# A change to a kernel

A Trainium2 kernel in Tile for eight cores. Each change is traced through the code before it is run; then its result is given, and at the end why.

## The inputs

From the reference program:

~~~python
kernel_name = 'mk_adaln_d1_jaxref_r8_96b43c'
~~~

The reference program's inputs, by name, type and shape, before any split over the cores:

~~~text
L0_attn_x: bfloat16 [4, 512, 128]
L0_attn_W_qkv: bfloat16 [4, 128, 3072]
L0_attn_W_r: bfloat16 [4, 128, 1024]
L0_attn_W_o: bfloat16 [4, 1024, 128]
L0_attn_u: bfloat16 [16, 64]
L0_attn_v: bfloat16 [16, 64]
L0_attn_ln1_g: bfloat16 [4, 128]
L0_attn_ln1_b: bfloat16 [4, 128]
L0_attn_W_ff1: bfloat16 [4, 128, 512]
L0_attn_b_ff1: bfloat16 [4, 512]
L0_attn_W_ff2: bfloat16 [4, 512, 128]
L0_attn_b_ff2: bfloat16 [4, 128]
L0_attn_ln2_g: bfloat16 [4, 128]
L0_attn_ln2_b: bfloat16 [4, 128]
L0_ffn_W1: bfloat16 [8, 128, 512]
L0_ffn_b1: bfloat16 [8, 512]
L0_ffn_W2: bfloat16 [8, 512, 128]
L0_ffn_b2: bfloat16 [8, 128]
L0_ffn_gate_W: bfloat16 [128, 8]
L0_ffn_shared_W: bfloat16 [128, 128]
L0_ffn_shared_b: bfloat16 [128]
L0_ffn_gamma: bfloat16 [128]
L0_ffn_beta: bfloat16 [128]
L0_c: bfloat16 [4, 128]
L0_wmod: bfloat16 [128, 768]
~~~

## The kernel

This version passes the check below.

~~~python
import numpy as np
import concourse.bass as bass
from concourse import mybir
BF = mybir.dt.bfloat16
F32 = mybir.dt.float32
AF = mybir.ActivationFunctionType
ALU = mybir.AluOpType
AX = mybir.AxisListType
N_LAYERS, N_HEADS, D, DH, DF = 4, 16, 128, 64, 512
B, S, E = 4, 512, 8
def input_shard_spec():
    return {}
def _pos_encoding_t():
    pos = np.arange(S - 1, -1, -1, dtype=np.float32)
    freq = (1.0 / 10000.0 ** (np.arange(0, D, 2, dtype=np.float32) / D)).astype(np.float32)
    ang = pos[:, None] * freq[None, :]
    return np.ascontiguousarray(np.concatenate([np.sin(ang), np.cos(ang)], axis=-1).T.astype(np.float32))
def _true_max_path(tc, ins, out, rT_dram, ident_dram):
    nc = tc.nc
    g = {k: v for k, v in ins.items()}
    with (
        tc.sbuf_pool(name="s_const", bufs=1) as cp,
        tc.sbuf_pool(name="s_state", bufs=1) as st,
        tc.sbuf_pool(name="s_work", bufs=1) as wk,
        tc.psum_pool(name="s_ps", bufs=1) as ps,
    ):
        ident = cp.tile([128, 128], BF, name="s_ident")
        nc.gpsimd.dma_start(out=ident[:], in_=ident_dram[:, :])
        rT = cp.tile([128, S], BF, name="s_rT")
        nc.gpsimd.dma_start(out=rT[:], in_=rT_dram[:, :])
        ones = cp.tile([1, 128], BF, name="s_ones")
        nc.vector.memset(ones[:], 1.0)
        mhalf = cp.tile([128, 1], F32, name="s_mhalf")
        nc.vector.memset(mhalf[:], -0.5)
        big = ps.tile([128, 512], F32, name="s_big")
        big2 = ps.tile([128, 512], F32, name="s_big2")
        tp = ps.tile([128, 512], BF, name="s_tp")
        def load(name, shape, src, dtype=BF):
            t = wk.tile(shape, dtype, name=name, tag=name)
            nc.sync.dma_start(out=t[:], in_=src)
            return t
        def rows(name, src_row, n=D):
            return load(name, [128, n], src_row.partition_broadcast(128))
        def normalize(dst, src):
            stt = wk.tile([128, 6], F32, name="s_bn", tag="s_bn")
            mv = wk.tile([128, 2], F32, name="s_mv", tag="s_mv")
            nc.vector.bn_stats(stt[:], src)
            nc.vector.bn_aggr(mv[:], stt[:])
            rs = wk.tile([128, 1], F32, name="s_rs", tag="s_rs")
            nc.gpsimd.tensor_scalar(rs[:], mv[:, 1:2], 1e-5, None, op0=ALU.add)
            nc.gpsimd.tensor_tensor(rs[:], rs[:], mhalf[:], op=ALU.pow)
            nc.vector.tensor_scalar(dst, src, mv[:, 0:1], rs[:], op0=ALU.subtract, op1=ALU.mult)
        def mul_add(t, m, a):
            nc.vector.tensor_tensor(t, t, m, op=ALU.mult)
            nc.vector.tensor_tensor(t, t, a, op=ALU.add)
        x = st.tile([128, 4, D], F32, name="s_x")
        h = st.tile([128, 4, D], F32, name="s_h")
        acc = st.tile([128, 4, D], F32, name="s_acc")
        hT = st.tile([128, S], BF, name="s_hT")
        mod = st.tile([128, 6, D], F32, name="s_mod")
        comb = st.tile([128, 4, E], F32, name="s_comb")
        def transpose_tokens(src):
            hb = wk.tile([128, 4, D], BF, name="s_hb", tag="s_hb")
            nc.vector.tensor_copy(hb[:], src)
            for t in range(4):
                nc.tensor.transpose(tp[:, t * 128:(t + 1) * 128], hb[:, t, :], ident[:])
            nc.vector.tensor_copy(hT[:], tp[:])
        with tc.For_i(0, B, 1) as b:
            xb = load("s_xb", [128, 4, D], g["L0_attn_x"][bass.ds(b, 1), :, :].rearrange("o (t p) d -> p (o t) d", p=128))
            nc.vector.tensor_copy(x[:], xb[:])
            c = load("s_c", [128, 1], g["L0_c"][bass.ds(b, 1), :].rearrange("o d -> d o"))
            th = wk.tile([128, 1], F32, name="s_th", tag="s_th")
            nc.scalar.activation(th[:], c[:], AF.Tanh, scale=0.5)
            nc.vector.tensor_scalar(th[:], th[:], 1.0, 0.5, op0=ALU.add, op1=ALU.mult)
            cb = wk.tile([128, 128], F32, name="s_cb", tag="s_cb")
            nc.vector.tensor_scalar(th[:], th[:], c[:], None, op0=ALU.mult)
            nc.vector.tensor_copy(cb[:], th[:].to_broadcast([128, 128]))
            wmb = load("s_wmb", [128, 6 * D], g["L0_wmod"][:, :])
            wm = wk.tile([128, 6 * D], F32, name="s_wm", tag="s_wm")
            nc.vector.tensor_copy(wm[:], wmb[:])
            for i in range(2):
                nc.tensor.matmul(big[:, 0:384], cb[:], wm[:, i * 384:(i + 1) * 384], start=True, stop=True)
                nc.vector.tensor_copy(mod[:, 3 * i:3 * i + 3, :], big[:, 0:384].rearrange("p (a d) -> p a d", a=3))
            for i in (1, 4):
                nc.vector.tensor_scalar(mod[:, i, :], mod[:, i, :], 1.0, None, op0=ALU.add)
            for i in (2, 5):
                sg = wk.tile([128, D], F32, name="s_sg", tag="s_sg")
                ab = wk.tile([128, D], F32, name="s_ab", tag="s_ab")
                nc.vector.tensor_scalar(sg[:], mod[:, i, :], 0.0, 2.0, op0=ALU.is_ge, op1=ALU.mult)
                nc.vector.tensor_scalar(sg[:], sg[:], -1.0, None, op0=ALU.add)
                nc.vector.tensor_scalar(ab[:], mod[:, i, :], -1.0, None, op0=ALU.mult)
                nc.vector.tensor_tensor(ab[:], ab[:], mod[:, i, :], op=ALU.max)
                nc.vector.tensor_scalar(ab[:], ab[:], 0.25, None, op0=ALU.max)
                nc.vector.tensor_tensor(mod[:, i, :], ab[:], sg[:], op=ALU.mult)
            for t in range(4):
                normalize(h[:, t, :], x[:, t, :])
                mul_add(h[:, t, :], mod[:, 1, :], mod[:, 0, :])
            with tc.For_i(0, N_LAYERS, 1) as l:
                transpose_tokens(h[:])
                nc.vector.memset(acc[:], 0.0)
                with tc.For_i(0, N_HEADS, 1) as hd:
                    wqkv = wk.tile([128, 3, DH], BF, name="s_wqkv", tag="s_wqkv")
                    for j in range(3):
                        nc.sync.dma_start(out=wqkv[:, j, :], in_=g["L0_attn_W_qkv"][bass.ds(l, 1), :, bass.ds(hd * DH + j * N_HEADS * DH, DH)].rearrange("o d f -> d (o f)"))
                    wr = load("s_wr", [128, DH], g["L0_attn_W_r"][bass.ds(l, 1), :, bass.ds(hd * DH, DH)].rearrange("o d f -> d (o f)"))
                    wo = load("s_wo", [DH, D], g["L0_attn_W_o"][bass.ds(l, 1), bass.ds(hd * DH, DH), :].rearrange("o f d -> f (o d)"))
                    u = load("s_u", [DH, 1], g["L0_attn_u"][bass.ds(hd, 1), :].rearrange("o f -> f o"))
                    v = load("s_v", [DH, 1], g["L0_attn_v"][bass.ds(hd, 1), :].rearrange("o f -> f o"))
                    vmu = wk.tile([DH, 1], BF, name="s_vmu", tag="s_vmu")
                    nc.vector.tensor_tensor(vmu[:], v[:], u[:], op=ALU.subtract)
                    qT = wk.tile([DH, S], BF, name="s_qT", tag="s_qT")
                    kT = wk.tile([DH, S], BF, name="s_kT", tag="s_kT")
                    krT = wk.tile([DH, S], BF, name="s_krT", tag="s_krT")
                    crow = wk.tile([1, S], BF, name="s_crow", tag="s_crow")
                    vt = wk.tile([128, 4, DH], BF, name="s_vt", tag="s_vt")
                    nc.tensor.matmul(big[0:DH, :], wqkv[:, 0, :], hT[:], start=True, stop=True)
                    nc.vector.tensor_scalar(qT[:], big[0:DH, :], u[:], None, op0=ALU.add)
                    nc.tensor.matmul(big[0:DH, :], wr[:], rT[:], start=True, stop=True)
                    nc.vector.tensor_copy(krT[:], big[0:DH, :])
                    nc.tensor.matmul(big[0:DH, :], wr[:], rT[:], start=True, stop=False)
                    nc.tensor.matmul(big[0:DH, :], wqkv[:, 1, :], hT[:], start=False, stop=True)
                    nc.vector.tensor_copy(kT[:], big[0:DH, :])
                    nc.tensor.matmul(big[0:1, :], vmu[:], krT[:], start=True, stop=True)
                    nc.vector.tensor_copy(crow[:], big[0:1, :])
                    for t in range(4):
                        nc.tensor.matmul(big[:, t * DH:(t + 1) * DH], hT[:, t * 128:(t + 1) * 128], wqkv[:, 2, :], start=True, stop=True)
                    nc.vector.tensor_copy(vt[:], big[:, 0:4 * DH].rearrange("p (t f) -> p t f", t=4))
                    for t in range(4):
                        nc.tensor.matmul(big[:], qT[:, t * 128:(t + 1) * 128], kT[:], start=True, stop=False)
                        nc.tensor.matmul(big[:], ones[:], crow[:], start=False, stop=True)
                        m = wk.tile([128, 1], F32, name="s_m", tag="s_m")
                        nc.vector.reduce_max(m[:], big[:], axis=AX.X)
                        nc.vector.tensor_scalar(m[:], m[:], -0.125, None, op0=ALU.mult)
                        p = wk.tile([128, S], BF, name="s_p", tag="s_p")
                        lsum = wk.tile([128, 1], F32, name="s_l", tag="s_l")
                        nc.scalar.activation(p[:], big[:], AF.Exp, bias=m[:], scale=0.125, accum_out=lsum[:])
                        for k in range(4):
                            nc.tensor.transpose(tp[:, k * 128:(k + 1) * 128], p[:, k * 128:(k + 1) * 128], ident[:])
                        pT = wk.tile([128, S], BF, name="s_pT", tag="s_pT")
                        nc.vector.tensor_copy(pT[:], tp[:])
                        for k in range(4):
                            nc.tensor.matmul(big2[:, 0:DH], pT[:, k * 128:(k + 1) * 128], vt[:, k, :], start=(k == 0), stop=(k == 3))
                        nc.vector.reciprocal(lsum[:], lsum[:])
                        o = wk.tile([128, DH], BF, name="s_o", tag="s_o")
                        nc.vector.tensor_scalar(o[:], big2[:, 0:DH], lsum[:], None, op0=ALU.mult)
                        nc.tensor.transpose(tp[0:DH, 0:128], o[:], ident[:])
                        oT = wk.tile([DH, 128], BF, name="s_oT", tag="s_oT")
                        nc.vector.tensor_copy(oT[:], tp[0:DH, 0:128])
                        nc.tensor.matmul(big2[:, 0:D], oT[:], wo[:], start=True, stop=True)
                        nc.vector.tensor_tensor(acc[:, t, :], acc[:, t, :], big2[:, 0:D], op=ALU.add)
                def lrow(nm, src, n=D):
                    return rows(nm, g[src][bass.ds(l, 1), :].rearrange("o d -> (o d)"), n)
                g1, b1 = lrow("s_g1", "L0_attn_ln1_g"), lrow("s_b1", "L0_attn_ln1_b")
                g2, b2 = lrow("s_g2", "L0_attn_ln2_g"), lrow("s_b2", "L0_attn_ln2_b")
                bf2 = lrow("s_bf2", "L0_attn_b_ff2")
                bf1 = load("s_bf1", [128, 4], g["L0_attn_b_ff1"][bass.ds(l, 1), :].rearrange("o (c p) -> p (o c)", p=128))
                w1 = load("s_w1", [128, DF], g["L0_attn_W_ff1"][bass.ds(l, 1), :, :].rearrange("o d f -> d (o f)"))
                w2 = load("s_w2", [128, 4, D], g["L0_attn_W_ff2"][bass.ds(l, 1), :, :].rearrange("o (c p) d -> p (o c) d", p=128))
                for t in range(4):
                    nc.vector.tensor_tensor(h[:, t, :], h[:, t, :], acc[:, t, :], op=ALU.add)
                    normalize(acc[:, t, :], h[:, t, :])
                    mul_add(acc[:, t, :], g1[:], b1[:])
                transpose_tokens(acc[:])
                ffT = wk.tile([128, 4, S], BF, name="s_ffT", tag="s_ffT")
                for j in range(4):
                    nc.tensor.matmul(big[:], w1[:, j * 128:(j + 1) * 128], hT[:], start=True, stop=True)
                    nc.vector.tensor_scalar(ffT[:, j, :], big[:], bf1[:, j:j + 1], 0.0, op0=ALU.add, op1=ALU.max)
                for t in range(4):
                    for j in range(4):
                        nc.tensor.matmul(big2[:, 0:D], ffT[:, j, t * 128:(t + 1) * 128], w2[:, j, :], start=(j == 0), stop=(j == 3))
                    nc.vector.tensor_tensor(acc[:, t, :], big2[:, 0:D], bf2[:], op=ALU.add)
                    normalize(h[:, t, :], acc[:, t, :])
                    mul_add(h[:, t, :], g2[:], b2[:])
            for t in range(4):
                nc.vector.tensor_tensor(h[:, t, :], h[:, t, :], mod[:, 2, :], op=ALU.mult)
                nc.vector.tensor_tensor(x[:, t, :], x[:, t, :], h[:, t, :], op=ALU.add)
                normalize(h[:, t, :], x[:, t, :])
                mul_add(h[:, t, :], mod[:, 4, :], mod[:, 3, :])
            transpose_tokens(h[:])
            gwb = load("s_gwb", [128, E], g["L0_ffn_gate_W"][:, :])
            gw = wk.tile([128, E], F32, name="s_gw", tag="s_gw")
            nc.vector.tensor_copy(gw[:], gwb[:])
            ident32 = wk.tile([128, 128], F32, name="s_ident32", tag="s_ident32")
            nc.vector.tensor_copy(ident32[:], ident[:])
            hT32 = wk.tile([128, S], F32, name="s_hT32", tag="s_hT32")
            for t in range(4):
                nc.tensor.transpose(big[:, t * 128:(t + 1) * 128], h[:, t, :], ident32[:])
            nc.vector.tensor_copy(hT32[:], big[:])
            sw = load("s_sw", [128, D], g["L0_ffn_shared_W"][:, :])
            sbias = rows("s_sb", g["L0_ffn_shared_b"][:])
            gam, bet = rows("s_gam", g["L0_ffn_gamma"][:]), rows("s_bet", g["L0_ffn_beta"][:])
            for t in range(4):
                nc.tensor.matmul(big2[:, 0:E], hT32[:, t * 128:(t + 1) * 128], gw[:], start=True, stop=True)
                lg = wk.tile([128, E], F32, name="s_lg", tag="s_lg")
                nc.vector.tensor_copy(lg[:], big2[:, 0:E])
                top = wk.tile([128, 8], F32, name="s_top", tag="s_top")
                nc.vector.max(top[:], lg[:])
                nc.vector.memset(top[:, 2:8], -3.0e38)
                gone = wk.tile([128, E], F32, name="s_gone", tag="s_gone")
                nc.vector.match_replace(out=gone[:], in_to_replace=top[:], in_values=lg[:], imm_value=3.0e38)
                nm = wk.tile([128, 1], F32, name="s_nm", tag="s_nm")
                nc.vector.tensor_scalar(nm[:], top[:, 0:1], -1.0, None, op0=ALU.mult)
                ex = wk.tile([128, E], F32, name="s_ex", tag="s_ex")
                nc.scalar.activation(ex[:], lg[:], AF.Exp, bias=nm[:])
                nc.vector.tensor_tensor(gone[:], gone[:], lg[:], op=ALU.not_equal)
                nc.vector.tensor_tensor(ex[:], ex[:], gone[:], op=ALU.mult)
                nc.vector.reduce_sum(nm[:], ex[:], axis=AX.X)
                nc.vector.reciprocal(nm[:], nm[:])
                nc.vector.tensor_scalar(comb[:, t, :], ex[:], nm[:], None, op0=ALU.mult)
            for t in range(4):
                nc.tensor.matmul(big2[:, 0:D], hT[:, t * 128:(t + 1) * 128], sw[:], start=True, stop=True)
                nc.vector.tensor_tensor(acc[:, t, :], big2[:, 0:D], sbias[:], op=ALU.add)
                nc.scalar.activation(acc[:, t, :], acc[:, t, :], AF.Gelu)
                nc.vector.tensor_scalar(acc[:, t, :], acc[:, t, :], 0.5, None, op0=ALU.mult)
            for e in range(E):
                w1 = load("s_w1", [128, DF], g["L0_ffn_W1"][e, :, :])
                w2 = load("s_w2", [128, 4, D], g["L0_ffn_W2"][e, :, :].rearrange("(c p) d -> p c d", p=128))
                bf1 = load("s_bf1", [128, 4], g["L0_ffn_b1"][e, :].rearrange("(c p) -> p c", p=128))
                b1f = wk.tile([128, 4], F32, name="s_b1f", tag="s_b1f")
                nc.vector.tensor_copy(b1f[:], bf1[:])
                bf2 = rows("s_bf2", g["L0_ffn_b2"][e, :])
                ffT = wk.tile([128, 4, S], BF, name="s_ffT", tag="s_ffT")
                for j in range(4):
                    nc.tensor.matmul(big[:], w1[:, j * 128:(j + 1) * 128], hT[:], start=True, stop=True)
                    nc.scalar.activation(ffT[:, j, :], big[:], AF.Gelu, bias=b1f[:, j:j + 1])
                for t in range(4):
                    for j in range(4):
                        nc.tensor.matmul(big2[:, 0:D], ffT[:, j, t * 128:(t + 1) * 128], w2[:, j, :], start=(j == 0), stop=(j == 3))
                    tmp = wk.tile([128, D], F32, name="s_tmp", tag="s_tmp")
                    nc.vector.tensor_tensor(tmp[:], big2[:, 0:D], bf2[:], op=ALU.add)
                    nc.vector.scalar_tensor_tensor(acc[:, t, :], tmp[:], comb[:, t, e:e + 1], acc[:, t, :], op0=ALU.mult, op1=ALU.add)
            ob = wk.tile([128, 4, D], BF, name="s_ob", tag="s_ob")
            for t in range(4):
                normalize(h[:, t, :], acc[:, t, :])
                mul_add(h[:, t, :], gam[:], bet[:])
                nc.vector.tensor_tensor(h[:, t, :], h[:, t, :], mod[:, 5, :], op=ALU.mult)
                nc.vector.tensor_tensor(ob[:, t, :], h[:, t, :], x[:, t, :], op=ALU.add)
            nc.gpsimd.dma_start(out=out[bass.ds(b, 1), :, :].rearrange("o (t p) d -> p (o t) d", p=128), in_=ob[:])
def kernel(tc, ins, outs):
    import ml_dtypes
    nc = tc.nc
    pid = nc.partition_id()
    rT_dram = nc.inline_tensor(_pos_encoding_t().astype(ml_dtypes.bfloat16), name="pos_t")
    ident_dram = nc.inline_tensor(np.eye(128).astype(ml_dtypes.bfloat16), name="ident")
    with tc.If(pid == 0):
        _true_max_path(tc, ins, outs[0], rT_dram, ident_dram)
~~~

## The check

Each version is built for the chip and then run in the instruction-level simulator with its race detector on. The run must end, and the outputs must be finite and agree with the reference within bounds. A version can fail by a data race, a semaphore race, a deadlock, NaN or inf, wrong values, a read of memory that it has not written, or a refusal by the build. The simulator fills memory that was never written with NaN and refuses most reads of bytes that still belong to an earlier tile. Tile gives a tile its slot at its first write; tiles of one tag take their slots in the order in which the code first writes them, while other ready work may be reordered; a deadlock over slots is found when the kernel is built.

## Change 1, to the kernel above

~~~diff
--- before.py
+++ after.py
@@ -236,11 +236,451 @@
                 nc.vector.tensor_tensor(h[:, t, :], h[:, t, :], mod[:, 5, :], op=ALU.mult)
                 nc.vector.tensor_tensor(ob[:, t, :], h[:, t, :], x[:, t, :], op=ALU.add)
             nc.gpsimd.dma_start(out=out[bass.ds(b, 1), :, :].rearrange("o (t p) d -> p (o t) d", p=128), in_=ob[:])
+def _fast_path(tc, ins, out, rT_dram, ident_dram, pid):
+    nc = tc.nc
+    G, J, T = 4, 2, 64
+    PE_, DVE, ACT, POOL = nc.tensor, nc.vector, nc.scalar, nc.gpsimd
+    groups = [list(range(8))]
+    ET = mybir.EngineType
+    with (
+        tc.sbuf_pool(name="const", bufs=1) as cp,
+        tc.sbuf_pool(name="xch", bufs=1) as xp,
+        tc.sbuf_pool(name="qk", bufs=3) as qp,
+        tc.sbuf_pool(name="prob", bufs=4) as pp,
+        tc.sbuf_pool(name="work", bufs=4) as wk,
+        tc.psum_pool(name="psS", bufs=2) as psS,
+        tc.psum_pool(name="psV", bufs=2) as psV,
+        tc.psum_pool(name="psM", bufs=2) as psM,
+    ):
+        x = cp.tile([128, 2, D], BF, name="x")
+        for p in range(2):
+            for j in range(J):
+                (nc.sync, nc.scalar)[j].dma_start(out=x[j * 64:j * 64 + 64, p, :], in_=ins["L0_attn_x"][2 * p + j, bass.ds(pid * T, T), :])
+        NR = 4 + 2 + 16 + 16 + 32
+        rowt = cp.tile([NR, 128], BF, name="rowt")
+        o = 0
+        col = {}
+        def row_load(key, src, n, eng):
+            nonlocal o
+            eng.dma_start(out=rowt[o:o + n, :], in_=src)
+            col[key] = o
+            o += n
+        row_load("c", ins["L0_c"][:, :], 4, nc.sync)
+        ident = cp.tile([128, 128], BF, name="ident")
+        nc.scalar.dma_start(out=ident[:], in_=ident_dram[:, :])
+        row_load("u", ins["L0_attn_u"].flatten().rearrange("(r f) -> r f", f=128)[bass.ds(pid, 1), :], 1, nc.scalar)
+        row_load("v", ins["L0_attn_v"].flatten().rearrange("(r f) -> r f", f=128)[bass.ds(pid, 1), :], 1, nc.scalar)
+        wmod = cp.tile([128, 6, D], BF, name="wmod")
+        nc.sync.dma_start(out=wmod[:], in_=ins["L0_wmod"].rearrange("c (i d) -> c i d", i=6))
+        row_load("g1", ins["L0_attn_ln1_g"][:, :], 4, nc.gpsimd)
+        row_load("b1", ins["L0_attn_ln1_b"][:, :], 4, nc.gpsimd)
+        row_load("g2", ins["L0_attn_ln2_g"][:, :], 4, nc.gpsimd)
+        row_load("b2", ins["L0_attn_ln2_b"][:, :], 4, nc.gpsimd)
+        row_load("bf1", ins["L0_attn_b_ff1"].rearrange("l (c p) -> (l c) p", p=128), 16, nc.gpsimd)
+        row_load("mb1", ins["L0_ffn_b1"].rearrange("e (c p) -> (e c) p", p=128), 32, nc.gpsimd)
+        wqkv = cp.tile([128, N_LAYERS, 3, 128], BF, name="wqkv")
+        for j in range(3):
+            nc.sync.dma_start(out=wqkv[:, :, j, :], in_=ins["L0_attn_W_qkv"][:, :, bass.ds(pid * 128 + j * 1024, 128)].rearrange("l d f -> d l f"))
+        wr = cp.tile([128, N_LAYERS, 128], BF, name="wr")
+        nc.scalar.dma_start(out=wr[:], in_=ins["L0_attn_W_r"][:, :, bass.ds(pid * 128, 128)].rearrange("l d f -> d l f"))
+        rT = cp.tile([128, S], BF, name="rT")
+        nc.scalar.dma_start(out=rT[:], in_=rT_dram[:, :])
+        wo = cp.tile([128, N_LAYERS, 8, 128], BF, name="wo")
+        w1 = cp.tile([128, N_LAYERS, DF], BF, name="w1")
+        w2 = cp.tile([128, N_LAYERS, 4, D], BF, name="w2")
+        nc.sync.dma_start(out=wo[:, 0], in_=ins["L0_attn_W_o"][0].rearrange("(r f) d -> f r d", r=8))
+        nc.sync.dma_start(out=w1[:], in_=ins["L0_attn_W_ff1"].rearrange("l d f -> d l f"))
+        nc.sync.dma_start(out=w2[:], in_=ins["L0_attn_W_ff2"].rearrange("l (c p) d -> p l c d", p=128))
+        bf2 = cp.tile([128, N_LAYERS, D], BF, name="bf2")
+        nc.sync.dma_start(out=bf2[:], in_=ins["L0_attn_b_ff2"].flatten().partition_broadcast(128).rearrange("p (l d) -> p l d", l=N_LAYERS))
+        for l in range(1, N_LAYERS):
+            nc.sync.dma_start(out=wo[:, l], in_=ins["L0_attn_W_o"][l].rearrange("(r f) d -> f r d", r=8))
+        rowsb = cp.tile([128, 5, D], BF, name="rowsb")
+        for i, src in enumerate((ins["L0_attn_ln2_g"][3, :], ins["L0_attn_ln2_b"][3, :], ins["L0_ffn_gamma"][:], ins["L0_ffn_beta"][:], ins["L0_ffn_shared_b"][:])):
+            nc.sync.dma_start(out=rowsb[:, i, :], in_=src.partition_broadcast(128))
+        gw = cp.tile([128, E], BF, name="gw")
+        nc.sync.dma_start(out=gw[:], in_=ins["L0_ffn_gate_W"][:, :])
+        sw = cp.tile([128, D], BF, name="sw")
+        nc.sync.dma_start(out=sw[:], in_=ins["L0_ffn_shared_W"][:, :])
+        b2b = cp.tile([128, E, D], BF, name="b2b")
+        nc.sync.dma_start(out=b2b[:], in_=ins["L0_ffn_b2"].flatten().partition_broadcast(128).rearrange("p (e d) -> p e d", e=E))
+        mw1 = cp.tile([128, E, DF], BF, name="mw1")
+        mw2 = cp.tile([128, E, 4, D], BF, name="mw2")
+        for hf in range(2):
+            es = slice(hf * 4, hf * 4 + 4)
+            nc.sync.dma_start(out=mw1[:, es], in_=ins["L0_ffn_W1"][es].rearrange("e d f -> d e f"))
+            nc.sync.dma_start(out=mw2[:, es], in_=ins["L0_ffn_W2"][es].rearrange("e (c p) d -> p e c d", p=128))
+        LG = [(l, b) for l in range(N_LAYERS) for b in range(B)]
+        hown = {s: xp.tile([128, 3 * T], BF, name=f"hown{s[0]}_{s[1]}") for s in LG}
+        hall = {s: xp.tile([128, 8, T], BF, name=f"hall{s[0]}_{s[1]}") for s in LG}
+        vecT = {s: xp.tile([128, 8, T], BF, name=f"vecT{s[0]}_{s[1]}") for s in LG}
+        vrec = {s: xp.tile([128, 10, T], BF, name=f"vrec{s[0]}_{s[1]}") for s in LG}
+        fin = xp.tile([128, 2 * D], BF, name="fin")
+        fall = xp.tile([128, 8, 2 * D], BF, name="fall")
+        shared = [t for s in LG for t in (hall[s][:], vrec[s][:, 1:9, :])] + [fall[:]]
+        mhalf = cp.tile([128, 1], F32, name="mhalf")
+        avg = cp.tile([128, 128], BF, name="avg")
+        ffb = [cp.tile([128, 6, T], BF, name=f"ff{i}") for i in range(4)]
+        vmu = cp.tile([128, 2], BF, name="vmu")
+        colt = cp.tile([128, NR], F32, name="colt")
+        sil = cp.tile([128, B], F32, name="sil")
+        parts = [cp.tile([128, B], BF, name=f"silp{i}") for i in range(3)]
+        modT = cp.tile([128, 4, B], F32, name="modT")
+        krT = cp.tile([128, N_LAYERS, S], BF, name="krT")
+        ec = cp.tile([128, N_LAYERS, 8], F32, name="ec")
+        VP = cp.tile([128, N_LAYERS, B, 8, 65], BF, name="VP")
+        recs = cp.tile([128, N_LAYERS, B, 2, 4], F32, name="recs")
+        GG = cp.tile([128, 2, D], F32, name="GG")
+        GB = cp.tile([128, 2, D], F32, name="GB")
+        OG = cp.tile([128, 2, D], F32, name="OG")
+        OB = cp.tile([128, 2, D], F32, name="OB")
+        x1 = cp.tile([128, 2, D], F32, name="x1")
+        ident32 = cp.tile([128, 128], F32, name="ident32")
+        gw32 = cp.tile([128, E], F32, name="gw32")
+        h2T = cp.tile([128, 2, 128], BF, name="h2T")
+        h2T32 = cp.tile([128, 2, 128], F32, name="h2T32")
+        comb = cp.tile([128, 2, E], F32, name="comb")
+        acc = cp.tile([128, 2, D], F32, name="acc")
+        def cc_(key, i=0):
+            return colt[:, col[key] + i:col[key] + i + 1]
+        def misc(shape, dtype=F32):
+            return psM.tile(shape, dtype, name="misc", tag="misc")
+        def stats(src):
+            stt = wk.tile([128, 6], F32, name="bn", tag="bn")
+            mv = wk.tile([128, 2], F32, name="mv", tag="mv")
+            rs = wk.tile([128, 1], F32, name="rs", tag="rs")
+            DVE.bn_stats(stt[:], src)
+            DVE.bn_aggr(mv[:], stt[:])
+            POOL.tensor_scalar(rs[:], mv[:, 1:2], 1e-5, None, op0=ALU.add)
+            POOL.tensor_tensor(rs[:], rs[:], mhalf[:], op=ALU.pow)
+            return mv, rs
+        def scale(dst, src, st):
+            mv, rs = st
+            DVE.tensor_scalar(dst, src, mv[:, 0:1], rs[:], op0=ALU.subtract, op1=ALU.mult)
+        def normalize(dst, src):
+            scale(dst, src, stats(src))
+        with tc.collective(replica_groups=groups, shared_outs=shared, sems=2 * len(LG) + 1) as cc, \
+                tc.manual_schedule(engines={ET.PE, ET.DVE, ET.Activation, ET.Pool}):
+            sems = iter(cc.sems)
+            def gather(dst, src):
+                s = next(sems)
+                n = cc.remote_dma_broadcast_einops(dst, src, remote_sem=s, repeat="R p f -> S p R f")
+                cc.wait_inc(s, n, acquire=[dst])
+            def scatter(dst, src):
+                s = next(sems)
+                n = cc.remote_dma_broadcast_einops(dst, src, remote_sem=s, rearrange="R p S f -> S p R f")
+                cc.wait_inc(s, n, acquire=[dst])
+            POOL.memset(mhalf[:], -0.5)
+            zs = []
+            for p in range(2):
+                z = wk.tile([128, D], BF, name="z", tag="z")
+                zs.append((z, stats(x[:, p, :])))
+            for p in range(2):
+                scale(zs[p][0][:], x[:, p, :], zs[p][1])
+            DVE.memset(rowt[:, :], 0.0) if False else None
+            tps = misc([128, 1024], BF)
+            PE_.transpose(tps[:, 0:4], rowt[0:4, :], ident[0:4, 0:4])
+            DVE.tensor_copy(colt[:, 0:4], tps[:, 0:4])
+            cs = colt[:, 0:4]
+            ACT.activation(sil[:], cs, AF.Tanh, scale=0.5)
+            DVE.tensor_scalar(sil[:], sil[:], 1.0, 0.5, op0=ALU.add, op1=ALU.mult)
+            DVE.tensor_tensor(sil[:], sil[:], cs, op=ALU.mult)
+            for i in range(3):
+                DVE.tensor_copy(parts[i][:], sil[:])
+                if i < 2:
+                    DVE.tensor_tensor(sil[:], sil[:], parts[i][:], op=ALU.subtract)
+            mT = misc([128, 4, B])
+            for k, i in enumerate((0, 1, 3, 4)):
+                for a in range(3):
+                    PE_.matmul(mT[:, k, :], wmod[:, i, :], parts[a][:], start=(a == 0), stop=(a == 2))
+            DVE.tensor_copy(modT[:], mT[:])
+            for k in (1, 3):
+                DVE.tensor_scalar(modT[:, k, :], modT[:, k, :], 1.0, None, op0=ALU.add)
+            for p in range(2):
+                tp = misc([128, 1024], BF)
+                PE_.transpose(tp[:, 0:128], zs[p][0][:], ident[:])
+                for j in range(J):
+                    b = 2 * p + j
+                    DVE.tensor_scalar(hown[0, b][:, T:2 * T], tp[:, j * T:j * T + T], modT[:, 1, b:b + 1], modT[:, 0, b:b + 1], op0=ALU.mult, op1=ALU.add)
+                    gather(hall[0, b][:], hown[0, b][:, T:2 * T])
+            tps = misc([128, 1024], BF)
+            PE_.transpose(tps[:, 0:NR], rowt[:], ident[0:NR, 0:NR])
+            DVE.tensor_copy(colt[:, 4:NR], tps[:, 4:NR])
+            POOL.memset(vmu[:], 0.0)
+            POOL.memset(avg[:], 1.0 / 128)
+            for h in range(2):
+                hs = slice(h * 64, h * 64 + 64)
+                DVE.tensor_tensor(vmu[hs, h:h + 1], colt[hs, col["v"]:col["v"] + 1], colt[hs, col["u"]:col["u"] + 1], op=ALU.subtract)
+            def position_keys(l):
+                kp = misc([128, S])
+                PE_.matmul(kp[:], wr[:, l, :], rT[:], start=True, stop=True)
+                ACT.copy(krT[:, l, :], kp[:])
+                cps = misc([128, 4, 2])
+                for k in range(4):
+                    PE_.matmul(cps[:, k, :], krT[:, l, k * 128:(k + 1) * 128], vmu[:], start=True, stop=True)
+                ACT.activation(ec[:, l, :], cps[:].rearrange("p k h -> p (k h)"), AF.Exp, scale=0.125)
+                POOL.tensor_copy(VP[:, l, :, :, 64], ec[:, l, :].unsqueeze(1).to_broadcast([128, B, 8]))
+            def zero_pads(l):
+                for b in range(B):
+                    s = (l, b)
+                    POOL.memset(hown[s][:, 0:T], 0.0)
+                    POOL.memset(hown[s][:, 2 * T:3 * T], 0.0)
+                    POOL.memset(vrec[s][:, 0, :], 0.0)
+                    POOL.memset(vrec[s][:, 9, :], 0.0)
+            position_keys(0)
+            zero_pads(0)
+            for f in ffb:
+                POOL.memset(f[:, 0, :], 0.0)
+                POOL.memset(f[:, 5, :], 0.0)
+            events = []
+            def at(t, fn, *a):
+                events.append((t, len(events), fn, a))
+            PER = 5.2
+            U = PER / 4
+            live = {}
+            def proj_q(s):
+                l, b = s
+                hT = hall[s][:].rearrange("p r t -> p (r t)")
+                ps_ = misc([128, S])
+                PE_.matmul(ps_[:], wqkv[:, l, 0, :], hT, start=True, stop=True)
+                q = qp.tile([128, S], BF, name="q", tag="q")
+                ACT.activation(q[:], ps_[:], AF.Identity, bias=cc_("u"))
+                live["q", s] = q
+            def proj_k(s):
+                l, b = s
+                hT = hall[s][:].rearrange("p r t -> p (r t)")
+                ps_ = misc([128, S])
+                PE_.matmul(ps_[:], wqkv[:, l, 1, :], hT, start=True, stop=True)
+                k = qp.tile([128, S], BF, name="k", tag="k")
+                DVE.tensor_tensor(k[:], ps_[:], krT[:, l, :], op=ALU.add)
+                live["k", s] = k
+            def proj_v(s):
+                l, b = s
+                hT = hall[s][:].rearrange("p r t -> p (r t)")
+                ps_ = misc([128, 8, 64])
+                for k in range(4):
+                    PE_.matmul(ps_[:, 2 * k:2 * k + 2, :], hT[:, k * 128:(k + 1) * 128], wqkv[:, l, 2, :], start=True, stop=True)
+                DVE.tensor_tensor(VP[:, l, b, :, 0:64], ps_[:], ec[:, l, :].unsqueeze(2).to_broadcast([128, 8, 64]), op=ALU.mult)
+            def score(s, u):
+                qh, kp = u // 2, u % 2
+                q, k = live["q", s], live["k", s]
+                sT = psS.tile([128, 2, 2, 256], F32, name="sT", tag="sT")
+                for i in range(2):
+                    kt = 2 * kp + i
+                    for h in range(2):
+                        hs = slice(h * 64, h * 64 + 64)
+                        PE_.matmul(sT[:, h, i, :], k[hs, kt * 128:(kt + 1) * 128], q[hs, qh * 256:qh * 256 + 256], start=(i == 0), stop=(i == 1), skip_group_check=True)
+                live["s", s, u] = sT
+            def expo(s, u):
+                p = pp.tile([128, 2, 2, 256], BF, name="p", tag="p")
+                ACT.activation(p[:], live.pop(("s", s, u))[:], AF.Exp, scale=0.125)
+                live["p", s, u] = p
+            def weigh(s, u):
+                l, b = s
+                qh, kp = u // 2, u % 2
+                if kp == 0:
+                    live["pv", s, qh] = psV.tile([128, 2, 2, 65], F32, name="pv", tag="pv")
+                pv, p = live["pv", s, qh], live.pop(("p", s, u))
+                for i in range(2):
+                    for t in range(2):
+                        for h in range(2):
+                            PE_.matmul(pv[:, t, h, :], p[:, h, i, t * 128:(t + 1) * 128], VP[:, l, b, 2 * (2 * kp + i) + h, :],
+                                       start=(u % 2 == 0 and i == 0 and t == 0 and h == 0), stop=(kp == 1 and i == 1), skip_group_check=True)
+            def norm(s, qh):
+                l, b = s
+                pv = live.pop(("pv", s, qh))
+                vec = wk.tile([128, 2, 2, 64], BF, name="vec", tag="vec")
+                rc = recs[:, l, b, qh, :]
+                DVE.reciprocal(rc, pv[:, :, :, 64].rearrange("p t h -> p (t h)"))
+                DVE.tensor_tensor(vec[:].rearrange("p t h f -> p (t h) f"), pv[:, :, :, 0:64].rearrange("p t h f -> p (t h) f"), rc.unsqueeze(2).to_broadcast([128, 4, 64]), op=ALU.mult)
+                live["vec", s, qh] = vec
+            def vec_t(s, qh):
+                vec = live.pop(("vec", s, qh))
+                tp = misc([128, 1024], BF)
+                for t in range(2):
+                    PE_.transpose(tp[:, t * 128:(t + 1) * 128], vec[:, t].rearrange("p h f -> p (h f)"), ident[:])
+                DVE.tensor_copy(vecT[s][:].rearrange("p r t -> p (r t)")[:, qh * 256:qh * 256 + 256], tp[:, 0:256])
+                if qh == 1:
+                    scatter(vrec[s][:, 1:9, :], vecT[s][:])
+            def out_proj(s):
+                l, b = s
+                e = b % 2
+                y = misc([128, D])
+                vr = vrec[s][:].rearrange("p r t -> p (r t)")
+                PE_.matmul(y[:], hown[s][:, (1 - e) * T:(1 - e) * T + 128], ident[:], start=True, stop=False)
+                for r in range(8):
+                    a = (r + 1 - e) * T
+                    PE_.matmul(y[:], vr[:, a:a + 128], wo[:, l, r, :], start=False, stop=(r == 7))
+                live["y", s] = (y, stats(y[:]))
+            def ff_in(s):
+                l, b = s
+                e = b % 2
+                y, st = live.pop(("y", s))
+                z = wk.tile([128, D], BF, name="z", tag="z")
+                scale(z[:], y[:], st)
+                tp = misc([128, 1024], BF)
+                PE_.transpose(tp[:, 0:128], z[:], ident[:])
+                h1 = wk.tile([128, T], BF, name="h1", tag="h1")
+                DVE.tensor_scalar(h1[:], tp[:, e * T:e * T + T], cc_("g1", l), cc_("b1", l), op0=ALU.mult, op1=ALU.add)
+                live["h1", s] = h1
+            def ff_mid(s):
+                l, b = s
+                h1 = live.pop(("h1", s))
+                f = misc([128, 4, T])
+                ff = ffb[b]
+                for c in range(4):
+                    PE_.matmul(f[:, c, :], w1[:, l, c * 128:(c + 1) * 128], h1[:], start=True, stop=True)
+                for c in range(4):
+                    DVE.tensor_scalar(ff[:, c + 1, :], f[:, c, :], cc_("bf1", l * 4 + c), 0.0, op0=ALU.add, op1=ALU.max)
+            def ff_out(s):
+                l, b = s
+                e = b % 2
+                fr = ffb[b][:].rearrange("p c t -> p (c t)")
+                y2 = misc([128, D])
+                PE_.matmul(y2[:], avg[:], bf2[:, l, :], start=True, stop=False)
+                for c in range(4):
+                    a = (c + 1 - e) * T
+                    PE_.matmul(y2[:], fr[:, a:a + 128], w2[:, l, c, :], start=False, stop=(c == 3))
+                live["y2", s] = (y2, stats(y2[:]))
+            def send_h(s):
+                l, b = s
+                e = b % 2
+                y2, st = live.pop(("y2", s))
+                z = wk.tile([128, D], BF, name="z", tag="z")
+                scale(z[:], y2[:], st)
+                tp = misc([128, 1024], BF)
+                PE_.transpose(tp[:, 0:128], z[:], ident[:])
+                n = (l + 1, b)
+                DVE.tensor_scalar(hown[n][:, T:2 * T], tp[:, e * T:e * T + T], cc_("g2", l), cc_("b2", l), op0=ALU.mult, op1=ALU.add)
+                gather(hall[n][:], hown[n][:, T:2 * T])
+            def finish_attn(s):
+                l, b = s
+                p, e = b // 2, b % 2
+                rs_ = slice(e * T, e * T + T)
+                y2, st = live.pop(("y2", s))
+                z = wk.tile([128, D], F32, name="z2f", tag="z2f")
+                scale(z[:], y2[:], st)
+                DVE.tensor_tensor(z[rs_, :], z[rs_, :], GG[rs_, p, :], op=ALU.mult)
+                DVE.tensor_tensor(x1[rs_, p, :], z[rs_, :], GB[rs_, p, :], op=ALU.add)
+            def make_gates(p):
+                gp = misc([128, 2, D])
+                for a in range(3):
+                    sbc = wk.tile([128, 2, 64], BF, name="sbc", tag="sbc")
+                    POOL.tensor_copy(sbc[:], parts[a][:, 2 * p:2 * p + 2].unsqueeze(2).to_broadcast([128, 2, 64]))
+                    for k, i in enumerate((2, 5)):
+                        PE_.matmul(gp[:, k, :], sbc[:].rearrange("p j t -> p (j t)"), wmod[:, i, :], start=(a == 0 and k == 0), stop=(a == 2), skip_group_check=True)
+                sg = wk.tile([128, 2, D], F32, name="sg", tag="sg")
+                ab = wk.tile([128, 2, D], F32, name="ab", tag="ab")
+                ga = wk.tile([128, 2, D], F32, name="ga", tag="ga")
+                DVE.tensor_copy(ga[:], gp[:])
+                DVE.tensor_scalar(sg[:], ga[:], 0.0, 2.0, op0=ALU.is_ge, op1=ALU.mult)
+                DVE.scalar_tensor_tensor(ab[:], ga[:], -1.0, ga[:], op0=ALU.mult, op1=ALU.max)
+                POOL.tensor_scalar(ab[:], ab[:], 0.25, None, op0=ALU.max)
+                POOL.tensor_scalar(sg[:], sg[:], -1.0, None, op0=ALU.add)
+                POOL.tensor_tensor(ga[:], ab[:], sg[:], op=ALU.mult)
+                POOL.tensor_tensor(GG[:, p, :], ga[:, 0, :], rowsb[:, 0, :], op=ALU.mult)
+                POOL.tensor_tensor(GB[:, p, :], ga[:, 0, :], rowsb[:, 1, :], op=ALU.mult)
+                POOL.tensor_tensor(GB[:, p, :], GB[:, p, :], x[:, p, :], op=ALU.add)
+                POOL.tensor_tensor(OG[:, p, :], ga[:, 1, :], rowsb[:, 2, :], op=ALU.mult)
+                POOL.tensor_tensor(OB[:, p, :], ga[:, 1, :], rowsb[:, 3, :], op=ALU.mult)
+            def ffn_in(g):
+                z = wk.tile([128, D], F32, name="z2f", tag="z2f")
+                normalize(z[:], x1[:, g, :])
+                tp = misc([128, 128])
+                PE_.transpose(tp[:], z[:], ident32[:])
+                for j in range(J):
+                    b = 2 * g + j
+                    js = slice(j * T, j * T + T)
+                    DVE.tensor_scalar(h2T32[:, g, js], tp[:, js], modT[:, 3, b:b + 1], modT[:, 2, b:b + 1], op0=ALU.mult, op1=ALU.add)
+                DVE.tensor_copy(h2T[:, g, :], h2T32[:, g, :])
+                POOL.tensor_tensor(OB[:, g, :], OB[:, g, :], x1[:, g, :], op=ALU.add)
+                lp = misc([128, E])
+                PE_.matmul(lp[:], h2T32[:, g, :], gw32[:], start=True, stop=True)
+                lg = wk.tile([128, E], F32, name="lg", tag="lg")
+                DVE.tensor_copy(lg[:], lp[:])
+                top = wk.tile([128, 8], F32, name="top", tag="top")
+                DVE.max(top[:], lg[:])
+                nm = wk.tile([128, 1], F32, name="nm", tag="nm")
+                DVE.tensor_scalar(nm[:], top[:, 0:1], -1.0, None, op0=ALU.mult)
+                DVE.memset(top[:, 2:8], -3.0e38)
+                gone = wk.tile([128, E], F32, name="gone", tag="gone")
+                DVE.match_replace(out=gone[:], in_to_replace=top[:], in_values=lg[:], imm_value=3.0e38)
+                ex = wk.tile([128, E], F32, name="ex", tag="ex")
+                ACT.activation(ex[:], lg[:], AF.Exp, bias=nm[:])
+                DVE.tensor_tensor(gone[:], gone[:], lg[:], op=ALU.not_equal)
+                DVE.tensor_tensor(ex[:], ex[:], gone[:], op=ALU.mult)
+                DVE.reduce_sum(nm[:], ex[:], axis=AX.X)
+                DVE.reciprocal(nm[:], nm[:])
+                DVE.tensor_scalar(comb[:, g, :], ex[:], nm[:], None, op0=ALU.mult)
+            for i, s in enumerate(LG):
+                t0 = i * PER
+                t4 = t0 + 4 * U
+                at(t0 - 2.4, proj_q, s)
+                at(t0 - 2.2, proj_k, s)
+                at(t0 - 1.2, proj_v, s)
+                for u in range(4):
+                    at(t0 + (u - 1) * U - 0.1, score, s, u)
+                    at(t0 + u * U, expo, s, u)
+                    at(t0 + (u + 1) * U + 0.05, weigh, s, u)
+                for qh in range(2):
+                    at(t0 + (2 * qh + 2) * U + 0.3, norm, s, qh)
+                    at(t0 + (2 * qh + 2) * U + 1.0, vec_t, s, qh)
+                at(t4 + 3.6, out_proj, s)
+                at(t4 + 5.6, ff_in, s)
+                at(t4 + 6.3, ff_mid, s)
+                at(t4 + 7.0, ff_out, s)
+                if s[0] < N_LAYERS - 1:
+                    at(t4 + 9.2, send_h, s)
+                else:
+                    at(t4 + 9.2, finish_attn, s)
+                    if s[1] % 2:
+                        at(t4 + 10.0, ffn_in, s[1] // 2)
+            for l in range(1, N_LAYERS):
+                at((l - 1) * 4 * PER + 0.6 * PER, position_keys, l)
+                at((l - 1) * 4 * PER + 1.6 * PER, zero_pads, l)
+            at(2.5 * PER, make_gates, 0)
+            at(3.5 * PER, make_gates, 1)
+            at(4.5 * PER, POOL.tensor_copy, ident32[:], ident[:])
+            at(4.5 * PER, POOL.tensor_copy, gw32[:], gw[:])
+            for t, _, fn, a in sorted(events, key=lambda e: e[:2]):
+                fn(*a)
+            hT2 = h2T[:].rearrange("p g t -> p (g t)")
+            shp = misc([128, 2, D])
+            for g in range(2):
+                PE_.matmul(shp[:, g, :], avg[:], rowsb[:, 4, :], start=True, stop=False)
+                PE_.matmul(shp[:, g, :], h2T[:, g, :], sw[:], start=False, stop=True)
+            ACT.activation(acc[:], shp[:], AF.Gelu)
+            DVE.tensor_scalar(acc[:], acc[:], 0.5, None, op0=ALU.mult)
+            for e in range(E):
+                a = psS.tile([128, 4, 256], F32, name="sT", tag="sT")
+                gt = pp.tile([128, 4, 256], BF, name="p", tag="p")
+                for c in range(4):
+                    PE_.matmul(a[:, c, :], mw1[:, e, c * 128:(c + 1) * 128], hT2, start=True, stop=True)
+                for c in range(4):
+                    ACT.activation(gt[:, c, :], a[:, c, :], AF.Gelu, bias=cc_("mb1", e * 4 + c))
+                ye = psV.tile([128, 2, D], F32, name="pv", tag="pv")
+                for g in range(2):
+                    PE_.matmul(ye[:, g, :], avg[:], b2b[:, e, :], start=True, stop=False)
+                    for c in range(4):
+                        PE_.matmul(ye[:, g, :], gt[:, c, g * 128:(g + 1) * 128], mw2[:, e, c, :], start=False, stop=(c == 3))
+                for g in range(2):
+                    DVE.scalar_tensor_tensor(acc[:, g, :], ye[:, g, :], comb[:, g, e:e + 1], acc[:, g, :], op0=ALU.mult, op1=ALU.add)
+            for g in range(2):
+                z = wk.tile([128, D], F32, name="z2f", tag="z2f")
+                normalize(z[:], acc[:, g, :])
+                DVE.tensor_tensor(z[:], z[:], OG[:, g, :], op=ALU.mult)
+                DVE.tensor_tensor(fin[:, g * D:(g + 1) * D], z[:], OB[:, g, :], op=ALU.add)
+            gather(fall[:], fin[:])
+        for p in range(2):
+            for j in range(J):
+                eng = (nc.sync, nc.scalar)[j]
+                eng.dma_start(out=out[2 * p + j].rearrange("(r t) d -> t r d", r=8), in_=fall[j * T:(j + 1) * T, :, p * D:(p + 1) * D])
 def kernel(tc, ins, outs):
     import ml_dtypes
     nc = tc.nc
     pid = nc.partition_id()
     rT_dram = nc.inline_tensor(_pos_encoding_t().astype(ml_dtypes.bfloat16), name="pos_t")
     ident_dram = nc.inline_tensor(np.eye(128).astype(ml_dtypes.bfloat16), name="ident")
-    with tc.If(pid == 0):
-        _true_max_path(tc, ins, outs[0], rT_dram, ident_dram)
+    ins = {k: v[tuple(slice(None) for _ in v.shape)] for k, v in ins.items()}
+    out = outs[0][:, :, :]
+    _fast_path(tc, ins, out, rT_dram, ident_dram, pid)
~~~

### Trace

1. Hunks in order.
   - Hunk 1 adds `_fast_path`, with three `bufs=1`-style or small SBUF pool families and the PSUM pools `psS` (tag `sT`), `psV` (tag `pv`) and `psM` (tag `misc`), `bufs=2` each.
   - It loads all weights once, declares 16 sets of `hown/hall/vecT/vrec`, and takes `2 * len(LG) + 1` = 33 collective semaphores.
   - Inside `tc.manual_schedule` over PE, DVE, Activation and Pool, it sorts a list of timed events and calls them in that order; an expert tail follows.
   - Hunk 2: `kernel` drops `tc.If(pid == 0)` and runs the fast path on every core.

2. Row table. `NR = 4 + 2 + 16 + 16 + 32` = 70. The loads give c 4, u 1, v 1, g1/b1/g2/b2 16, bf1 16 and mb1 32, which is 70. The first transpose reads only `rowt[0:4, :]`. The second reads all 70 rows, each written by a DMA. Transpose widths 4 and 70 are even, so by the Trainium skill's PSUM page these 2-byte transposes zero no half-word after the last element. No fault there.

3. SBUF space. The large items are `vrec` 20480, `VP` 16640, `hall` 16384, `vecT` 16384, `wo`, `mw1` and `mw2` 8192 each, and `hown` 6144. The `sg/ab/ga` tags take 12288, `p` 8192, and `q` plus `k` 6144. With the rest the sum is near 160 KiB, well under 208 KiB.

4. PSUM banks. `sT` is 2*2*256*4 = 4096 bytes, two banks, times 2 = 4. `pv` is 1040 bytes, one bank, times 2 = 2. `misc` is at most 2048 bytes, one bank, times 2 = 2. The total is 8 banks, exactly full.

5. Accumulation bits. In `score`, head h owns bank h of `sT`. `start=(i == 0)` clears that bank, and i=1 writes other columns whose bits are clear, so it overwrites. The two row tiles (h=0 and h=1) write different banks. In `weigh`, only the first matmul starts; the other seven of the first pass find clear bits and the `kp=1` pass adds. `make_gates` has the same shape. `ye` opens g=1 only after g=0 is complete. These sums come out right.

6. Attention algebra. The score is (q+u)·(k+kr), and `ec` = exp((v-u)·kr/8) multiplies V and also fills column 64. The row sum therefore carries the same factor, and `norm` divides by it. There is no max subtraction; nothing printed bounds the inputs, so overflow can be neither shown nor excluded.

7. Exchange buffers. Each (l, b) has its own `hown/hall/vecT/vrec`, so no remote write reuses bytes. Each gather and scatter takes its own semaphore and `wait_inc` names the destination. The pads of `hown` and `vrec` are written by `zero_pads(l)`, whose events come ahead of the readers of that layer: layer 1 at 1.6*5.2 = 8.3, against `out_proj` of (1,0) at 29.6.

8. Question: can the two `misc` slots cover every live tile? Most helpers drain their tile within the call. Two do not.
   - `out_proj` keeps it: `live["y", s] = (y, stats(y[:]))`. It is last read by `scale(z[:], y[:], st)` in `ff_in`, from t4+3.6 to t4+5.6.
   - `ff_out` keeps it: `live["y2", s] = (y2, stats(y2[:]))`. It is last read in `send_h`, from t4+7.0 to t4+9.2.

9. First trips, with PER = 5.2, U = 1.3 and t4 = t0 + 5.2. Item 0 has t0=0: `ff_out` at 12.2, `send_h` at 14.4. Item 1 has t0=5.2: `out_proj` at 10.4+3.6 = 14.0, `ff_in` at 16.0. So from 14.0 to 14.4 both slots are held, one by `y2` of item 0 and one by `y` of item 1. Before that, `make_gates(0)` at 13.0, `proj_q` of item 3 at 13.2 and `proj_k` at 13.4 each use the one remaining slot and give it back.

10. Question: is a third `misc` tile asked for inside that window? Item 2 has t0=10.4, and `at(t0 + (2 * qh + 2) * U + 1.0, vec_t, s, qh)` with qh=0 gives 10.4+2.6+1.0 = 14.0, nominally a tie with `out_proj` of item 1. The order decides: if `vec_t` goes first, it takes and frees a slot before `y` and all is well.

11. The tie in doubles, with u = 2^-50. PER is 5.2+0.2u, 2U is 2.6+0.1u, and the double 3.6 is 3.6+0.1u. Between 8 and 16 the spacing is 2u.
    - `vec_t`: 2*PER is 10.4+0.4u exactly. Adding 2U gives 13+0.5u, which rounds to 13, and adding 1.0 gives 14.0.
    - `out_proj`: t4 = PER+PER = 10.4+0.4u. Adding 3.6 gives 14+0.5u, which rounds to 14.0.
    
    The times are equal, so `sorted(events, key=lambda e: e[:2])` falls to the index. Item 1's events were appended before item 2's, so `out_proj` of item 1 is called first.

12. Following it. PE order is then `y` matmuls of item 1, then the `vec_t` transposes of item 2 into a new `misc` tile. Both slots are held. `y` is freed by `ff_in` at 16.0 and `y2` by `send_h` at 14.4; both frees are DVE `scale` calls. In DVE order the copy `DVE.tensor_copy(vecT[s]...` of `vec_t` stands before both. That copy waits for the transpose, the transpose waits for a slot, and the slot waits for a `scale` that DVE reaches only after the copy. This is a cycle, if the printed order is kept on these engines, as `tc.manual_schedule(engines={ET.PE, ET.DVE, ET.Activation, ET.Pool})` reads. If ready work could be reordered there, `send_h`'s `scale` could overtake and break it; that manager's body is not printed.

13. Remaining windows. `proj_v` of item 3 is at 15.6-1.2 = 14.4, tied in decimal with `send_h` of item 0; it would need a third slot too if it came first. Between `ff_in` and `ff_out` nothing stays held. `q` and `k` with three buffers each see at most two live generations. Expert-tail tiles release in step.

14. Weighing. Buffers, sums and accumulation bits hold up. The one fault traced to the end is the third `misc` request at time 14.0 while `y2` of item 0 and `y` of item 1 occupy both slots, a cycle between PE and DVE over PSUM slots. It would be met when the build assigns slots, before any value is computed. The remaining doubt is whether the manual schedule really pins program order, and, less so, the unguarded exponent. The forecast is a deadlock found at build.

Verdict before the run: it deadlocks (chance of passing: 27 in 100).

### Result

The version deadlocked.

~~~text
concourse.bass_interp.DeadlockException: Deadlock detected!
Tile misc_750 (needed by I-751, InstMatmult from kernel.py::501) is waiting for a slot of tag 'misc' (without tag= or offset=, a tile's tag is its name) of pool 'psM' (bufs=2); all of that tag's slots are held by misc_667, misc_733.
If the tiles on a line above must be live at the same time, raise bufs= for their tag or give some of them another tag.
Core 0, ins I-752, InstMatmult from kernel.py::501 deadlocked waiting for instruction I-751, InstMatmult from kernel.py::501 to start in instruction I-752
Core 0, ins I-753, InstTensorCopy from kernel.py::502 deadlocked waiting for instruction I-752, InstMatmult from kernel.py::501 to complete in instruction I-753
Core 0, ins I-753, InstTensorCopy from kernel.py::502 deadlocked waiting for instruction I-751, InstMatmult from kernel.py::501 to complete in instruction I-753
Core 0, ins I-755, InstMatmult from kernel.py::472 deadlocked waiting for instruction I-752, InstMatmult from kernel.py::501 to start in instruction I-755
Core 0, ins I-756, InstMatmult from kernel.py::472 deadlocked waiting for instruction I-755, InstMatmult from kernel.py::472 to start in instruction I-756
Core 0, ins I-757, InstMatmult from kernel.py::472 deadlocked waiting for instruction I-755, InstMatmult from kernel.py::472 to start in instruction I-757
Core 0, ins I-758, InstMatmult from kernel.py::472 deadlocked waiting for instruction I-756, InstMatmult from concourse/kernel
~~~

## Trying a fix

Steps 8 to 12 found it. Tile misc_750 belongs to `vec_t`: I-751 and I-752 are its transposes, and I-753 its copy. Holders misc_667 and misc_733 are likely `y2` and `y`. Both must leave PSUM inside their helpers; `psM` has no spare bank.

~~~diff
--- before.py
+++ after.py
@@ -512,5 +512,7 @@
                     a = (r + 1 - e) * T
                     PE_.matmul(y[:], vr[:, a:a + 128], wo[:, l, r, :], start=False, stop=(r == 7))
-                live["y", s] = (y, stats(y[:]))
+                ysb = wk.tile([128, D], F32, name="ysb", tag="ysb")
+                DVE.tensor_copy(ysb[:], y[:])
+                live["y", s] = (ysb, stats(ysb[:]))
             def ff_in(s):
                 l, b = s
@@ -542,5 +544,7 @@
                     a = (c + 1 - e) * T
                     PE_.matmul(y2[:], fr[:, a:a + 128], w2[:, l, c, :], start=False, stop=(c == 3))
-                live["y2", s] = (y2, stats(y2[:]))
+                ysb = wk.tile([128, D], F32, name="ysb", tag="ysb")
+                DVE.tensor_copy(ysb[:], y2[:])
+                live["y2", s] = (ysb, stats(ysb[:]))
             def send_h(s):
                 l, b = s
~~~

Every `misc` tile is now last read inside the helper that fills it, so no later `misc` request waits on a `scale` behind it. The fp32 copies keep the values. Tag `ysb` needs at most two of its four slots and adds 2 KiB per partition to about 160 KiB. The remaining risk is a fault that the deadlock hid, in the exchange or the values; it weighs less than the closed cycle. Chance of passing: 77 in 100.

The patched version passed the check.

The pass shows that no slot cycle is left and the values hold; the patched version was not run on a chip. The patch cures the fault: `scale` still runs late, but on SBUF. It gives up 2 KiB of SBUF per partition and adds two DVE copies per item. "Both must leave PSUM" is too strong: copying `y2` alone leaves `vec_t` a slot at 14.0. "About 160 KiB" is about 173 KiB.

## Why change 1 failed

A tile waits for a free slot of its tag, and under `tc.manual_schedule` each engine that the call names keeps its issued order, so the `scale` that frees a slot must not stand behind work that waits for that slot. The rule comes from the message and from `tc.manual_schedule`. Before the change, `big`, `big2` and `tp` were each allocated once and written again in place, so no later PSUM tile waited for a slot.

On a chip. The build stops while the instructions are being ordered, so no program exists and nothing reaches a chip.

The trace in hindsight. The forecast of a deadlock was right, by the right cause: steps 9 to 12 hold.

Step 1 is false in "three `bufs=1`-style or small SBUF pool families": five SBUF pools are opened. Its "Hunk 2" is the tail of the one hunk that the diff prints. Step 3 is false in "near 160 KiB": the sum is about 173 KiB, still under 208. Step 5 is false in "the other seven of the first pass find clear bits": three do (i=0), and the four with i=1 add. Step 8 is incomplete in "It is last read in `send_h`": in layer 3 the last read of `y2` is in `finish_attn`, which the patch covers as well.

Step 12 left open whether the schedule pins order, since that body is not printed; the deadlock bears out that it does. Step 6's exponent doubt is settled only for the check's inputs, by the patched version's pass.

To carry over. When a hand-ordered schedule keeps a PSUM tile across events, list each held tile's first and last event times and compare the overlap, ties included, with that tag's `bufs`, counting the temporary tile each other event asks for. A count above `bufs` means that a tile waits; it is a deadlock where the read that would free a slot stands behind work that itself waits for that slot.
